# A change to a kernel

A Trainium2 kernel in raw Bass. Each change is traced through the code before it is run; then its result is given, and at the end why.

## The inputs

From the reference program:

~~~python
kernel_name = 'mk_xattn_ffn_d1_seqx_r8_0a059a'
~~~

The reference program's inputs, by name, type and shape:

~~~text
x: float32 [4, 256, 256]
ctx_1024: float32 [4, 256, 128]
L0_xattn_in_proj_w: float32 [256, 128]
L0_xattn_conv_w: float32 [256, 4]
L0_xattn_conv_b: float32 [256]
L0_xattn_x_proj_w: float32 [40, 256]
L0_xattn_dt_proj_w: float32 [256, 8]
L0_xattn_dt_proj_b: float32 [256]
L0_xattn_A_log: float32 [256, 16]
L0_xattn_D: float32 [256]
L0_ffn_Wg: float32 [256, 8]
L0_ffn_w1: float32 [8, 256, 1024]
L0_ffn_w2: float32 [8, 1024, 256]
~~~

## The kernel

This version passes the check below. Parts that the changes do not touch are left out, as marked.

~~~python
from contextlib import ExitStack
import numpy as np
import concourse.bass as bass
from concourse import mybir
F32 = mybir.dt.float32
F32R = mybir.dt.float32r
BF16 = mybir.dt.bfloat16
U32 = mybir.dt.uint32
ALU = mybir.AluOpType
ACT = mybir.ActivationFunctionType
AX = mybir.AxisListType
P = 128
B, L, DM = 4, 256, 256
DC = 128
DI, DS, TAPS, DR = 256, 16, 4, 8
EC = DI // P
T = B * L
TILES = T // P
BT = L // P
NE, TOPK, DFF = 8, 2, 1024
CAP = (5 * T * TOPK // NE + 3) // 4
SLOTS = NE * CAP
ET = (CAP + P - 1) // P
EROWS = [min(P, CAP - t * P) for t in range(ET)]
FC = DFF // P
KC = DM // P
ROW = DM + 2
# ... lines 28 to 34 stand in the diff
CEND = CBASE + BT * NE
NCONST = CEND + BT * NE
BC = 2 * DS
XPC = 2 * BC
WP = 4
FP = FC // WP
PAIRS = DS // 2
STEPS = B * PAIRS
DRING = 4
CASTS = 2
HRING = 3
SUMS = 2
SLOTS_DA = 2
W1_LATER = 4
EXP_SET = "natural_log_exp_and_others"
YBANK, CBANK, BBANK, WBANK, DABANK = 0, 1, 2, 3, 4
V0BANK = DABANK + 3
XBANK = [CBANK] + [BBANK] * (B - 1)
TOPAT = 2 * BT * NE
FAR = 8192.0
def c_bank(g):
    return WBANK if g == STEPS - 1 else CBANK
def cols(b):
    return slice(b * L, (b + 1) * L)
def tiles_of(b):
    return slice(b * BT, (b + 1) * BT)
def build(nc, x, ctx_t, inproj_t, xproj_t, dt_small, conv_w, chan, wg, w1, w2, consts, slot_numbers, sel,
          out):
    xe_dram = nc.dram_tensor("expert_rows", [SLOTS, ROW], F32, kind="Internal").ap()
    b_dram = nc.dram_tensor("b_rows", [B, DS, L], F32, kind="Internal").ap()
    with ExitStack() as ctx:
# ... lines 66 to 71 left out
        ch = sb("ch", [P, EC, NCH])
# ... lines 73 to 78 left out
        anegs = sb("anegs", [P, EC, DS])
# ... lines 80 to 104 left out
        slot = sb("slot", [P, TILES, TOPK])
        none0 = sb("none0", [P, BT])
        key = sb("key", [P, BT])
        sloti = sb("sloti", [P, TILES, TOPK], U32)
# ... lines 109 to 121 left out
        wdt = sm("wdt", [P, EC, DI])
        xnat = sm("xnat", [P, TILES, DM])
        zst = sm("zst", [P, TILES, DM])
        ctxs = sm("ctxs", [DC, T])
        xps = sm("xps", [P, EC, XPC])
# ... lines 127 to 129 left out
        sels = sm("sels", [XPC, BC], F32R)
        stack = sm("stack", [XPC, T], F32R)
        brow = sm("brow", [XPC, L])
        xnt = sm("xnt", [P, KC, BT * P])
        bsb = [sm(f"bsb{i}", [P, DS, L]) for i in range(2)]
        dbu = [sm(f"dbu{i}", [P, EC, 2, L]) for i in range(DRING)]
        h = [sm(f"h{i}", [P, EC, 2, L]) for i in range(HRING)]
        hc = [sm(f"hc{i}", [P, EC, 2, L]) for i in range(SUMS)]
        zs = w2raw
        conv0 = xnt
        spe, spl, spd, spt = [w1raw[:, i // 2, (i % 2) * EC * L:(i % 2 + 1) * EC * L].rearrange("p (c t) -> p c t", c=EC)
# ... lines 141 to 150 left out
        so_far = sb("so_far", [P, ET, DM])
        ps = ctx.enter_context(nc.psum_tensor("ps", [P, 8, 2 * L], F32))
        y = ps[:, YBANK, :].rearrange("p (t e) -> p t e", e=DI)
        def by_chunk(bank):
            return ps[:, bank, :].rearrange("p (c t) -> p c t", c=EC)
        def decays(r):
            return ps[:, DABANK + 2 * r:DABANK + 2 * r + 2, :]
        s = {n: ctx.enter_context(nc.semaphore(n)) for n in (
# ... lines 159 to 165 stand in the diff
            "oh_done pos_psum gates_done slots_done scattered0 scattered1 takes_done numbers_in meta_in "
            "w1hi_done w1lo_done w2hi_done w2lo_done xet_psum xthi_done xtlo_done meta_done "
            "h_psum hthi_done htlo_done o_psum o_done r_psum so_far_set so_far_in0 so_far_in1 so_far_in2 r_done res_out x1_out dve_step").split()}
        block = ctx.enter_context(nc.Block())
        @block.sync
        def _(sp):
            sp.dma_start(ctxs[:, cols(0)], ctx_t[:, cols(0)]).then_inc(s["ctx_in0"], 16)
            sp.dma_start(xps[:], xproj_t).then_inc(s["xps_in"], 16)
            sp.dma_start(xnat[:, tiles_of(0), :], x[:, tiles_of(0), :]).then_inc(s["x_in0"], 16)
            sp.dma_start(brow[0:XPC, 0:BC], sel).then_inc(s["sel_in"], 16)
            sp.dma_start(cst[:], consts).then_inc(s["small_in"], 16)
            sp.dma_start(wgs[:], wg).then_inc(s["small_in"], 16)
            sp.dma_start(ctxs[:, L:T], ctx_t[:, L:T]).then_inc(s["ctx_in"], 16)
            sp.dma_start(xnat[:, BT:TILES, :], x[:, BT:TILES, :]).then_inc(s["x_in"], 16)
            sp.dma_start(numbers[:], slot_numbers).then_inc(s["numbers_in"], 16)
            def spread_b(b):
                sp.wait_ge(s["brow_done"], b + 1)
                sp.dma_start(b_dram[b], brow[0:DS, :]).then_inc(s["brow_out"], 16)
# ... lines 184 to 186 left out
                for name, n0, n1 in (("b_lo_in", 0 if b else 2 * CASTS, PAIRS), ("b_hi_in", PAIRS, DS)):
                    sp.dma_start(bsb[b % 2][:, n0:n1, :], b_dram[b:b + 1, n0:n1, :].to_broadcast([P, n1 - n0, L])
                                 ).then_inc(s[name], 16)
            def x1_to_out(b):
                sp.wait_ge(s["x1_done"], b + 1)
                sp.dma_start(out[cols(b)].rearrange("(t p) d -> p t d", p=P), x1[:, tiles_of(b), :]
# ... lines 193 to 202 left out
            sp.wait_ge(s["delta_done"], EC * B)
# ... lines 204 to 238 left out
        def _(pool):
# ... lines 240 to 244 left out
            def z_rstd(n, tiles):
                pool.wait_ge(s["z_stats"], n)
                nc.gpsimd.tensor_scalar(vz[:, tiles], mvz[:, tiles, 1], EPS, None, ALU.add).then_inc(s["z_var"], 1)
                pool.wait_ge(s["z_var"], n)
                nc.gpsimd.tensor_tensor(rz[:, tiles], vz[:, tiles], nhalf[:, tiles], ALU.pow
                                        ).then_inc(s["z_rstd"], 1)
                pool.wait_ge(s["z_rstd"], n)
                nc.gpsimd.tensor_tensor(pmz[:, tiles], mvz[:, tiles, 0], rz[:, tiles], ALU.mult
                                        ).then_inc(s["z_mean"], 1)
                pool.wait_ge(s["z_mean"], n)
                nc.gpsimd.tensor_scalar(nmz[:, tiles], pmz[:, tiles], -1.0, None, ALU.mult
# ... lines 256 to 262 left out
            for c in range(EC):
                ins = nc.gpsimd.tensor_scalar(diagd[:, c, :], ident, ch[:, c, DSK:DSK + 1], None, ALU.mult)
            ins.then_inc(s["a_done"], 1)
            z_rstd(1, tiles_of(0))
# ... lines 267 to 270 left out
            def drive(j):
                b, p = divmod(j, PAIRS)
                pool.wait_ge(s["du_done"], b + 1)
# ... lines 274 to 279 left out
                nc.gpsimd.tensor_tensor(
                    dbu[j % DRING][:], du[:, :, None, cols(b)].to_broadcast([P, EC, 2, L]),
                    bsb[b % 2][:, None, 2 * p:2 * p + 2, :].to_broadcast([P, EC, 2, L]), ALU.mult
                ).then_inc(s["dbu_done"], 1)
            def softplus_d(b):
                pool.wait_ge(s["sp_exp"], b + 1)
                nc.gpsimd.tensor_scalar(spd, spe, 1.0, -1.0, ALU.add, ALU.add).then_inc(s["sp_d"], 1)
            def softplus_w(b):
                pool.wait_ge(s["sp_t"], b + 1)
                pool.wait_ge(s["sp_d"], b + 1)
                nc.gpsimd.tensor_tensor(spt, spt, spd, ALU.subtract).then_inc(s["sp_w"], 1)
            def softplus_delta(b):
                pool.wait_ge(s["sp_ln"], b + 1)
                pool.wait_ge(s["sp_w"], b + 1)
                nc.gpsimd.tensor_tensor(delta[:, :, cols(b)], spl, spt, ALU.add).then_inc(s["delta_done"], EC)
            def delta_u(b):
                pool.wait_ge(s["delta_done"], EC * (b + 1))
                nc.gpsimd.tensor_tensor(du[:, :, cols(b)], delta[:, :, cols(b)], u[:, :, cols(b)], ALU.mult
                                        ).then_inc(s["du_done"], 1)
            def add_x(b):
                pool.wait_ge(s["gate_done"], b + 1)
                nc.gpsimd.tensor_tensor(x1[:, tiles_of(b), :], x1[:, tiles_of(b), :], xnat[:, tiles_of(b), :], ALU.add
                                        ).then_inc(s["x1_done"], 1)
            def row_rstd(b):
                pool.wait_ge(s["ln_var"], b + 1)
                nc.gpsimd.tensor_scalar(vx[:, tiles_of(b)], mvx[:, tiles_of(b), 1], EPS, None, ALU.add
                                        ).then_inc(s["ln_eps"], 1)
                pool.wait_ge(s["ln_eps"], b + 1)
                nc.gpsimd.tensor_tensor(rx[:, tiles_of(b)], vx[:, tiles_of(b)], nhalf[:, tiles_of(b)], ALU.pow
                                        ).then_inc(s["ln_rstd"], 1)
            def send(b):
                pool.wait_ge(s["gates_done"], b + 1)
                pool.wait_ge(s["slots_done"], b + 1)
                for j in range(b * BT, (b + 1) * BT):
                    pool.wait_ge(s["xn_done"], j + 1)
                    for k in range(TOPK):
                        nc.gpsimd.indirect_dma_start(
                            xe_dram, bass.IndirectOffsetOnAxis(ap=sloti[:, j, k:k + 1], axis=0),
# ... lines 318 to 354 left out
            def fetch(e):
# ... lines 356 to 358 left out
                for t in range(ET):
                    nc.gpsimd.indirect_dma_start(
                        so_far[0:EROWS[t], t, :], None, out,
                        bass.IndirectOffsetOnAxis(ap=dst[0:EROWS[t], e * ET + t, :], axis=0),
                        bounds_check=T - 1, oob_is_err=False).then_inc(s[f"so_far_in{t}"], 16)
            def send_results(e):
                for t in range(ET):
                    pool.wait_ge(s["r_done"], ET * e + t + 1)
                    nc.gpsimd.indirect_dma_start(
                        out, bass.IndirectOffsetOnAxis(ap=dst[0:EROWS[t], e * ET + t, :], axis=0),
# ... lines 369 to 383 left out
        def _(act):
            act.dma_start(inps[:], inproj_t).then_inc(s["inp_in"], 16)
            act.dma_start(ch[:], chan).then_inc(s["ch_in"], 16)
# ... lines 387 to 389 left out
            def z_silu(tiles, scaled):
                act.wait_ge(s["z_scale"], scaled)
                for j in tiles:
                    ins = nc.scalar.activation(zs[:, j, :], xnat[:, j, :], ACT.Silu,
                                               bias=nmz[:, j:j + 1], scale=rz[:, j:j + 1])
                ins.then_inc(s["zs_done"], 1)
            def u_silu(b, bank):
                act.wait_ge(s["conv_psum"], b)
                for c in range(EC):
                    nc.scalar.activation(u[:, c, cols(b)], by_chunk(bank)[:, c, :], ACT.Silu,
                                         bias=ch[:, c, CB:CB + 1]).then_inc(s["u_done"], 1)
            def hi_rows(b):
                nc.scalar.activation(stack[:, cols(b)], ps[0:XPC, XBANK[b], 0:L], ACT.Copy).then_inc(s["hi_done"], 1)
            def b_rows(b):
                act.wait_ge(s["xp_psum"], b + 1)
                if b:
                    act.wait_ge(s["brow_out"], 16 * b)
                nc.scalar.activation(brow[0:DS, :], ps[0:DS, XBANK[b], 0:L], ACT.Copy).then_inc(s["brow_done"], 1)
            def decay_exps(b, bank):
# ... lines 409 to 415 stand in the diff
                act.wait_ge(s["sp_exp"], b + 1)
                nc.scalar.activation(spl, spe, ACT.Ln, bias=1.0).then_inc(s["sp_ln"], 1)
            def z_turned(b):
                act.wait_ge(s["zt_psum"], b + 1)
                nc.scalar.activation(zst[:, tiles_of(b), :], ps[:, WBANK, :].rearrange("p (j d) -> p j d", j=BT),
                                     ACT.Copy).then_inc(s["zt_done"], 1)
            def b_copy(j, bank):
                act.wait_ge(s["b_psum"], j + 1)
                nc.scalar.activation(bsb[0][:, 2 * j:2 * j + 2, :], by_chunk(bank), ACT.Copy
                                     ).then_inc(s["b_done"], 1)
            def decay(g):
                b, p = divmod(g, PAIRS)
                for c in range(EC):
# ... lines 429 to 432 left out
                    act.wait_ge(s["delta_done"], EC * b + c + 1)
                    for i in range(2):
                        n = 2 * p + i
                        ins = nc.scalar.activation(
                            decays(g % SLOTS_DA)[:, c, i * L + 1:(i + 1) * L],
                            delta[:, c, b * L + 1:(b + 1) * L],
                            ACT.Exp, scale=anegs[:, c, n:n + 1])
                    ins.then_inc(s["da_done"], 1)
            def x1_turned(b):
# ... lines 442 to 444 left out
                nc.scalar.activation(xnt[:], by_chunk(BBANK), ACT.Copy).then_inc(s["xt_done"], 1)
            def normalise(j):
                act.wait_ge(s["ln_scale"], j // BT + 1)
                nc.scalar.activation(xrow[:, j, :, 0:DM],
                                     x1[:, j:j + 1, :].to_broadcast([P, TOPK, DM]), ACT.Identity,
                                     bias=nmx[:, j:j + 1], scale=rx[:, j:j + 1]).then_inc(s["xn_done"], 1)
            def row_scales(b):
                act.wait_ge(s["ln_rstd"], b + 1)
                nc.scalar.activation(nrx[:, tiles_of(b)], rx[:, tiles_of(b)], ACT.Copy, scale=-1.0
                                     ).then_inc(s["ln_neg"], 1)
                act.wait_ge(s["ln_neg"], b + 1)
                for j in range(b * BT, (b + 1) * BT):
                    ins = nc.scalar.activation(nmx[:, j:j + 1], mvx[:, j, 0:1], ACT.Copy, scale=nrx[:, j:j + 1])
                ins.then_inc(s["ln_scale"], 1)
            def top_exp(b):
                act.wait_ge(s["oh_done"], b + 1)
                for j in range(b * BT, (b + 1) * BT):
                    ins = nc.scalar.activation(ntop[:, j:j + 1], top[:, j, 0:1], ACT.Copy, scale=nrx[:, j:j + 1])
                ins.then_inc(s["top_bias"], 1)
                act.wait_ge(s["top_bias"], b + 1)
                for j in range(b * BT, (b + 1) * BT):
                    ins = nc.scalar.activation(etop[:, j, :], top[:, j, :], ACT.Exp, bias=ntop[:, j:j + 1],
                                               scale=rx[:, j:j + 1])
                ins.then_inc(s["top_exp"], 1)
            def split_w1(e, m):
# ... lines 470 to 472 left out
                nc.scalar.activation(w1hi[:, :, fs], w1raw[:, :, fs], ACT.Copy
                                     ).then_inc(s["w1hi_done"], 1)
            act.wait_ge(s["wdt_psum"], 1)
            nc.scalar.activation(wdt[:], ps[:, YBANK, :].rearrange("p (k d) -> p k d", k=EC), ACT.Copy
                                 ).then_inc(s["wdt_done"], 1)
            act.wait_ge(s["ch_in"], 16)
            for c in range(EC):
                act.wait_ge(s["cv_done"], c + 1)
                nc.scalar.activation(u[:, c, cols(0)], conv0[:, c, :], ACT.Silu, bias=ch[:, c, CB:CB + 1]
# ... lines 482 to 491 stand in the diff
            hi_rows(0)
            b_copy(1, WBANK)
            act.wait_ge(s["a_neg"], 1)
            decay(0)
            decay(1)
            def silu_pieces(b, bank, tiles, scaled):
                nc.scalar.preload_act_table(ACT.Silu)
                u_silu(b, bank)
                z_silu(tiles, scaled)
                nc.scalar.preload_act_table_set(EXP_SET)
            for g in range(STEPS):
# ... lines 503 to 511 left out
                    silu_pieces(3, WBANK, range(3 * BT, TILES), 2)
                if nb < B:
                    if p == (1 if b else 2):
                        b_rows(nb)
                        hi_rows(nb)
                        decay_exps(nb, WBANK)
                        logs(nb)
                if b >= 1:
                    if p == (2 if b == B - 1 else 4):
# ... lines 521 to 533 stand in the diff
            for j in range((B - 1) * BT, TILES):
                normalise(j)
            top_exp(B - 1)
            def split_w2(e, m):
                fs = slice(m * FP, (m + 1) * FP)
                act.wait_ge(s["w2_in"], 16 * (e + 1))
                act.wait_ge(s["o_psum"], e)
                nc.scalar.activation(w2hi[:, fs, :], w2raw[:, fs, :], ACT.Copy).then_inc(s["w2hi_done"], 1)
            def rows_hi(e):
                act.wait_ge(s["xet_psum"], e + KC)
                nc.scalar.activation(xthi[:, :, bass.ds(e * CAP, CAP)], ps[:, 6:8, 0:CAP], ACT.Copy
# ... lines 545 to 548 left out
            def expert(e, first, last):
# ... lines 550 to 553 left out
                if not last:
# ... lines 555 to 557 left out
                if last:
                    for c in range(KC):
                        act.wait_ge(s["o_psum"], NE + c)
                        nc.scalar.activation(eot[:, c, :], ps[:, 4 + c, 0:CAP], ACT.Copy
                                             ).then_inc(s["o_done"], 1)
                else:
                    act.wait_ge(s["o_psum"], e + 1)
                    nc.scalar.activation(eot[:], ps[:, 4:6, 0:CAP], ACT.Copy).then_inc(s["o_done"], 1)
            for c in range(KC):
                act.wait_ge(s["xet_psum"], c + 1)
                nc.scalar.activation(xthi[:, c, 0:CAP], ps[:, 6 + c, 0:CAP], ACT.Copy
# ... lines 569 to 574 left out
        def _(pe):
            pe.wait_ge(s["ones_made"], 1)
            def keep_clock(n, bank):
                for _ in range(n):
                    nc.tensor.matmul(ps[:, bank, 0:P], onesf[:], onesf[:], start=True, stop=True)
            def x_proj(b, c, bank):
                return nc.tensor.matmul(ps[0:XPC, bank, 0:L], xps[:, c, :], u[:, c, cols(b)],
                                        start=(c == 0), stop=(c == EC - 1))
            def dt_bias(bank):
                for c in range(EC):
# ... lines 585 to 594 stand in the diff
                acc = by_chunk(bank)[:, c, :]
                for k in range(TAPS):
                    ins = nc.tensor.matmul(acc[:, k:L], cwb[:, TAPS - 1 - k, c * P:(c + 1) * P],
                                           ctxs[:, b * L:(b + 1) * L - k], start=(c == 0 and k == 0),
                                           stop=(k == TAPS - 1), skip_group_check=True)
                if c == EC - 1:
                    ins.then_inc(s["conv_psum"], 1)
            def z_turn(b):
                for n in range(2 * BT):
# ... lines 604 to 608 left out
            def b_cast(j, bank):
                for i in range(2):
                    n = 2 * j + i
                    for c in range(EC):
                        ins = nc.tensor.matmul(ps[:, bank, i * L:(i + 1) * L], xps[:, c, n:n + 1].to_broadcast([P, P]),
                                               u[:, c, cols(0)], start=(i == 0 and c == 0), stop=(c == EC - 1),
                                               skip_group_check=True)
                ins.then_inc(s["b_psum"], 1)
            def c_cast(g):
                b, p = divmod(g, PAIRS)
                pe.wait_ge(s["stack_done"], b + 1)
                if g == STEPS - 1:
                    pe.wait_ge(s["zt_done"], B)
                elif g:
                    pe.wait_ge(s["mult_done"], g)
                for i in range(2):
                    n = DS + 2 * p + i
                    ins = nc.tensor.matmul(ps[:, c_bank(g), i * L:(i + 1) * L], sels[:, n:n + 1].to_broadcast([XPC, P]),
                                           stack[:, cols(b)], start=(i == 0), stop=True, skip_group_check=True)
                ins.then_inc(s["c_psum"], 1)
            def open_sums(b):
                for t in range(BT):
                    for c in range(EC):
                        nc.tensor.matmul(y[:, t, c * P:(c + 1) * P],
                                         u[:, c, b * L + t * P:b * L + (t + 1) * P], diagd[:, c, :],
                                         start=(t == 0 and c == 0), stop=False, skip_group_check=True)
            def add_state(g, tiles):
                pe.wait_ge(s["mult_done"], g + 1)
                for t in tiles:
# ... lines 638 to 644 left out
            def turn(rows, first, last):
                for c in range(KC):
                    for t in range(BT):
                        ins = nc.tensor.matmul(
                            ps[:, BBANK, (2 * c + t) * P:(2 * c + t + 1) * P],
                            rows[:, t, c * P:(c + 1) * P], ident, start=(first and c == 0 and t == 0), stop=last,
                            is_transpose=True, skip_group_check=True)
                return ins
            def turn_x1(b):
                pe.wait_ge(s["x1_done"], b + 1)
                turn(x1[:, tiles_of(b), :], True, True).then_inc(s["xt_psum"], 1)
            def logits(b):
                pe.wait_ge(s["wg_done"], 1)
                pe.wait_ge(s["xt_done"], b + 1)
                for t in range(BT):
                    for c in range(KC):
                        ins = nc.tensor.matmul(ps[:, BBANK, t * NE:(t + 1) * NE],
# ... lines 662 to 665 left out
            def counts(b):
                pe.wait_ge(s["oh_done"], b + 1)
                before = ps[:, BBANK, 0:BT * NE].rearrange("p (t e) -> p t e", e=NE)
                nc.tensor.matmul(before, onesf[0:1, :], cst[0:1, CBASE:CBASE + BT * NE].rearrange("p (t e) -> p t e", e=NE),
                                 start=True, stop=False, skip_group_check=True)
                for k in range(TOPK):
                    last = nc.tensor.matmul(before, tri[:], oh[:, tiles_of(b), k, :], start=False, stop=False,
                                            skip_group_check=True)
                    for t in range(1, BT):
                        last = nc.tensor.matmul(before[:, t:BT, :], ones[:], oh[:, b * BT:(b + 1) * BT - t, k, :],
                                                start=False, stop=False, skip_group_check=True)
                    for j in range(b * BT):
                        last = nc.tensor.matmul(before, ones[:], oh[:, j:j + 1, k, :].to_broadcast([P, BT, NE]),
                                                start=False, stop=False, skip_group_check=True)
                last.then_inc(s["pos_psum"], 1)
            keep_clock(6, V0BANK)
            pe.wait_ge(s["inp_in"], 16)
            pe.wait_ge(s["ctx_in0"], 16)
# ... lines 684 to 699 stand in the diff
                    ins = x_proj(b, c, bank)
                ins.then_inc(s["xp_psum"], 1)
            pe.wait_ge(s["xps_in"], 16)
            b_cast(0, BBANK)
            project(0, XBANK[0])
            b_cast(1, WBANK)
            pe.wait_ge(s["ctx_in"], 16)
            pe.wait_ge(s["cw_done"], 1)
            conv(1, 0, YBANK)
            pe.wait_ge(s["sel_done"], 1)
            pe.wait_ge(s["brow_done"], 1)
            c_cast(0)
            conv(1, 1, YBANK)
            pe.wait_ge(s["small_in"], 32)
            pe.wait_ge(s["b_done"], 1)
            for c in range(KC):
                ins = nc.tensor.matmul(ps[:, BBANK, 0:NE], onesf[:], wgs[:, c, :], start=(c == 0),
                                       stop=(c == KC - 1))
            ins.then_inc(s["wg_psum"], 1)
            for g in range(STEPS):
# ... lines 720 to 734 stand in the diff
                        pe.wait_ge(s["u_done"], 2 * EC)
                    else:
                        pe.wait_ge(s["gate_done"], b)
                    open_sums(b)
                add_state(g, range(BT)).then_inc(s["ysum_done"], 1)
                if nb < B and p == (0 if b else 1):
                    pe.wait_ge(s["u_done"], EC * (nb + 1))
                    if b == 0:
                        pe.wait_ge(s["wg_done"], 1)
                        pe.wait_ge(s["b_done"], CASTS)
                    else:
                        pe.wait_ge(s["zt_done"], b)
                    if b >= 2:
                        pe.wait_ge(s["slots_done"], b - 1)
                    project(nb, XBANK[nb])
                    dt_bias(WBANK)
                    dt_part(nb, 0, WBANK)
                    dt_part(nb, 1, WBANK).then_inc(s["v_psum"], 1)
# ... lines 753 to 759 stand in the diff
                    elif nb < B:
                        pe.wait_ge(s["sp_t"], nb + 1)
# ... lines 762 to 767 stand in the diff
                        pe.wait_ge(s["brow_done"], nb + 1)
                    else:
                        pe.wait_ge(s["slots_done"], b - 1)
                    turn_x1(b - 1)
            def place_rows(c):
                for t in range(ET):
                    nc.tensor.matmul(ps[:, 6 + c, t * P:t * P + EROWS[t]],
                                     xe[0:EROWS[t], t, c * P:(c + 1) * P],
                                     cst[0:EROWS[t], CID:CID + EROWS[t]], start=(t == 0), stop=False,
                                     skip_group_check=True)
            pe.wait_ge(s["scan_done"], SLOTS_DA + STEPS)
            keep_clock(4, DABANK)
            pe.wait_ge(s["gate_done"], B)
            turn(zst[:, tiles_of(B - 1), :], False, True).then_inc(s["xt_psum"], 1)
            keep_clock(3, DABANK)
# ... lines 783 to 793 stand in the diff
                return nc.tensor.matmul(out_, lo_a, hi_b, start=False, stop=stop)
            def turn_rows(e):
                pe.wait_ge(s["xe_in"], 32 * (e + 1))
                for c in range(KC):
                    for t in range(ET):
                        ins = nc.tensor.transpose(ps[:, 6 + c, t * P:t * P + EROWS[t]],
                                                  xe[0:EROWS[t], t, c * P:(c + 1) * P],
                                                  cst[0:EROWS[t], CID:CID + EROWS[t]])
# ... lines 802 to 809 left out
            def expert(e, first, last):
# ... lines 811 to 815 left out
                if first:
# ... lines 817 to 828 left out
                for f in range(4 if first else 0, FC):
# ... lines 830 to 837 left out
                    if f == 1 and not first:
                        pe.wait_ge(s["o_done"], e)
                        turn_results(e - 1).then_inc(s["r_psum"], 1)
                if not last and not first:
# ... lines 842 to 847 left out
                for c in range(KC if last else 1):
                    for f in range(FC):
                        if first and f == 4:
# ... lines 851 to 855 left out
                        if last:
                            ins = out_part(f, c)
                        else:
                            for cc in range(KC):
                                ins = out_part(f, cc)
                    ins.then_inc(s["o_psum"], 1)
            for c in range(KC):
                for t in range(BT):
                    pe.wait_ge(s["takes_done"], t + 1)
                    pe.wait_ge(s["xn_done"], (B - 1) * BT + t + 1)
                    ins = nc.tensor.matmul(ps[:, 6 + c, 0:CAP], xrow[:, (B - 1) * BT + t, 0, c * P:(c + 1) * P],
# ... lines 867 to 872 stand in the diff
            expert(NE - 1, False, True)
            pe.wait_ge(s["r_done"], ET * (NE - 1))
            for c in range(KC):
                pe.wait_ge(s["o_done"], NE + c)
                ins = turn_results(NE - 1, [c])
            ins.then_inc(s["r_psum"], 1)
        @block.vector
        def _(dve):
# ... lines 881 to 885 left out
            def open_slot(r):
                nc.vector.memset(decays(r).rearrange("p b (n t) -> p b n t", t=L)[:, :, :, 0:1], 0.0
                                 ).then_inc(s["scan_done"], 1)
            def z_stats(tiles):
                for j in tiles:
                    ins = nc.vector.bn_stats(stats[:, j, :], xnat[:, j, :])
                return ins
            def z_variance(tiles, ins):
                link(ins)
                for j in tiles:
                    ins = nc.vector.bn_aggr(mvz[:, j, :], stats[:, j, :])
                ins.then_inc(s["z_stats"], 1)
            def lo_rows(b):
                dve.wait_ge(s["hi_done"], b + 1)
                dve.wait_ge(s["brow_done"], b + 1)
                nc.vector.tensor_tensor(stack[BC:2 * BC, cols(b)], ps[BC:2 * BC, XBANK[b], 0:L],
                                        stack[BC:2 * BC, cols(b)].bitcast(F32), ALU.subtract
                                        ).then_inc(s["stack_done"], 1)
            def softplus_t(b, bank):
                dve.wait_ge(s["sp_exp"], b + 1)
                if b:
                    dve.wait_ge(s["delta_done"], EC * b)
                nc.vector.scalar_tensor_tensor(out=spt, in0=by_chunk(bank), scalar=0.0, in1=spe,
                                               op0=ALU.max, op1=ALU.add).then_inc(s["sp_t"], 1)
# ... lines 910 to 912 left out
            for k, c, steps in ((0, 0, 0), (0, 1, 0), (1, 0, 1), (2, 0, 3), (1, 1, 2), (3, 0, 4), (2, 1, 5), (3, 1, 6)):
                bank = (WBANK, CBANK)[c]
                tap = ch[:, c, CONVW + TAPS - 1 - k:CONVW + TAPS - k]
                if k == 0:
                    ins = nc.vector.tensor_scalar(conv0[:, c, :], ps[:, bank, 0:L], tap, None, ALU.mult)
                else:
                    dve.wait_ge(s["cv_step"], steps)
                    ins = nc.vector.scalar_tensor_tensor(
                        out=conv0[:, c, k:L], in0=ps[:, bank, 0:L - k], scalar=tap, in1=conv0[:, c, k:L],
                        op0=ALU.mult, op1=ALU.add)
                ins.then_inc(s["cv_done" if k == TAPS - 1 else "cv_step"], 1)
            dve.wait_ge(s["x_in0"], 16)
# ... lines 925 to 933 stand in the diff
            dve.wait_ge(s["sp_w"], 1)
            dve.wait_ge(s["sp_ln"], 1)
            for c in range(EC):
                nc.vector.tensor_tensor(delta[:, c, cols(0)], spl[:, c, :], spt[:, c, :], ALU.add
                                        ).then_inc(s["delta_done"], 1)
            open_slot(1)
            dve.wait_ge(s["delta_done"], EC)
            nc.vector.tensor_tensor(du[:, :, cols(0)], delta[:, :, cols(0)], u[:, :, cols(0)], ALU.mult
                                    ).then_inc(s["du_done"], 1)
            dve.wait_ge(s["du_done"], 1)
            dve.wait_ge(s["b_done"], 1)
            nc.vector.tensor_tensor(
                dbu[0][:], du[:, :, None, cols(0)].to_broadcast([P, EC, 2, L]),
                bsb[0][:, None, 0:2, :].to_broadcast([P, EC, 2, L]), ALU.mult).then_inc(s["first_dbu"], 1)
            def scan(g):
                if g:
# ... lines 950 to 954 left out
                for c in range(EC):
                    dve.wait_ge(s["da_done"], EC * g + c + 1)
                    nc.vector.tensor_tensor_scan(h[g % HRING][:, c].rearrange("p n t -> p (n t)"),
                                                 decays(g % SLOTS_DA)[:, c, :],
                                                 dbu[g % DRING][:, c].rearrange("p n t -> p (n t)"), 0.0,
                                                 ALU.mult, ALU.add).then_inc(s["scan_done" if c else "half_done"], 1)
            def mult(g):
# ... lines 962 to 965 left out
                nc.vector.tensor_tensor(hc[g % SUMS][:].rearrange("p c n t -> p c (n t)"),
                                        h[g % HRING][:].rearrange("p c n t -> p c (n t)"),
                                        ps[:, c_bank(g):c_bank(g) + 1, :].to_broadcast([P, EC, 2 * L]),
                                        ALU.mult).then_inc(s["mult_done"], 1)
            def gate_y(b):
                dve.wait_ge(s["zt_done"], b + 1)
                dve.wait_ge(s["ysum_done"], PAIRS * (b + 1))
                rows = (zst if b == B - 1 else x1)[:, tiles_of(b), :]
                nc.vector.tensor_tensor(rows, y[:], zst[:, tiles_of(b), :], ALU.mult).then_inc(s["gate_done"], 1)
# ... lines 975 to 984 left out
            def choose(b):
                tiles = tiles_of(b)
                js = range(b * BT, (b + 1) * BT)
                dve.wait_ge(s["lg_psum"], b + 1)
                def lg(j):
                    return ps[:, BBANK, (j % BT) * NE:(j % BT + 1) * NE]
# ... lines 991 to 993 left out
                topi = ps[:, BBANK, TOPAT:TOPAT + BT * NE].bitcast(U32).rearrange("p (t e) -> p t e", e=NE)
# ... lines 995 to 997 left out
                nc.vector.tensor_tensor(
                    oh[:, tiles, :, :],
# ... lines 1000 to 1002 left out
            def find_key(b):
                dve.wait_ge(s["oh_done"], b + 1)
                link(nc.vector.tensor_tensor(none0[:], oh[:, tiles_of(b), 0, 0], oh[:, tiles_of(b), 1, 0], ALU.add))
                link(nc.vector.tensor_scalar(none0[:], none0[:], -FAR, FAR, ALU.mult, ALU.add))
                dve.wait_ge(s["pos_psum"], b + 1)
                at = ps[:, BBANK, 0:BT * NE].rearrange("p (t e) -> p t e", e=NE)
                link(nc.vector.tensor_tensor(key[:], at[:, :, 0], none0[:], ALU.add))
# ... lines 1010 to 1013 left out
            def place(b):
                tiles = tiles_of(b)
                dve.wait_ge(s["pos_psum"], b + 1)
                at = ps[:, BBANK, 0:BT * NE].rearrange("p (t e) -> p t e", e=NE)
                link(nc.vector.tensor_tensor(over[:], at, cst[:, CEND:CEND + BT * NE].rearrange("p (t e) -> p t e", e=NE),
                                             ALU.is_ge))
                link(nc.vector.scalar_tensor_tensor(out=place_of[:], in0=over[:], scalar=DROPPED, in1=at,
                                                    op0=ALU.mult, op1=ALU.add))
# ... lines 1022 to 1029 stand in the diff
                nc.vector.tensor_tensor(xrow[:, tiles, :, DM], etop[:, tiles, 0:TOPK],
                                        rsum[:, tiles, None].to_broadcast([P, BT, TOPK]), ALU.mult
                                        ).then_inc(s["gates_done"], 1)
            def low_w1(e, m):
                fs = slice(m * FP * P, (m + 1) * FP * P)
                dve.wait_ge(s["w1hi_done"], WP * e + m + 1)
                nc.vector.tensor_tensor(w1lo[:, :, fs], w1raw[:, :, fs], w1hi[:, :, fs].bitcast(F32),
                                        ALU.subtract).then_inc(s["w1lo_done"], 1)
            scan(0)
            lo_rows(0)
            for g in range(STEPS):
                b, p = divmod(g, PAIRS)
                if g + 1 < STEPS:
                    scan(g + 1)
# ... lines 1044 to 1050 stand in the diff
                if b == 0:
                    if p == 0:
                        dve.wait_ge(s["wg_psum"], 1)
                        nc.vector.scalar_tensor_tensor(
                            out=wgs[:], in0=ps[:, BBANK:BBANK + 1, 0:NE].to_broadcast([P, KC, NE]), scalar=-1.0 / DM,
                            in1=wgs[:], op0=ALU.mult, op1=ALU.add).then_inc(s["wg_done"], 1)
                    if p == 1:
                        dve.wait_ge(s["x_in"], 16)
                    if p in (1, 2, 3):
                        ins = z_stats(range(2 * p, 2 * p + 2))
                    if p == 3:
                        z_variance(range(BT, TILES), ins)
                if b >= 1:
                    if p == 0:
# ... lines 1065 to 1074 stand in the diff
            nc.vector.tensor_tensor(x1[:, tiles_of(last), :], zst[:, tiles_of(last), :], xnat[:, tiles_of(last), :],
                                    ALU.add).then_inc(s["x1_done"], 1)
            variance(last, row_stats(last))
# ... lines 1078 to 1083 stand in the diff
                else:
                    dve.wait_ge(s["xe_in"], 32 * (e + 1))
                for t0, t1, rows in ((0, 2, P), (2, 3, EROWS[2])):
                    tiles = bass.ds(e * ET + t0, t1 - t0)
                    two = meta0[0:rows, t0:t1, :] if first else xe[0:rows, t0:t1, DM:ROW]
                    nc.vector.tensor_copy(gates[0:rows, tiles, :], two[:, :, 0:1])
                    nc.vector.tensor_copy(dst[0:rows, tiles, :], two[:, :, 1:2]
                                          ).then_inc(s["meta_done"], 1)
            def rows_lo(e):
# ... lines 1093 to 1101 left out
            def gated_rows(e):
                dve.wait_ge(s["r_psum"], e + 1)
                for t in range(ET):
                    dve.wait_ge(s[f"so_far_in{t}"], 16 * (e + 1))
                    rows = slice(0, EROWS[t])
                    nc.vector.scalar_tensor_tensor(
                        out=eo[rows, t, :], in0=ps[rows, 6 + t // 2, (t % 2) * DM:(t % 2 + 1) * DM],
                        scalar=gates[rows, bass.ds(e * ET + t, 1), 0], in1=so_far[rows, t, :],
                        op0=ALU.mult, op1=ALU.add).then_inc(s["r_done"], 1)
            def expert(e, first, last):
                for f in range(FC):
                    hidden_lo(e, f)
                    if f == 3 and not first:
                        gated_rows(e - 1)
                    if last and f in (5, 6):
# ... lines 1117 to 1122 left out
                if first:
                    metas(0, True)
                if not last:
# ... lines 1126 to 1137 left out
            gated_rows(NE - 1)
def kernel(x, ctx_1024, L0_xattn_in_proj_w, L0_xattn_conv_w, L0_xattn_conv_b, L0_xattn_x_proj_w,
           L0_xattn_dt_proj_w, L0_xattn_dt_proj_b, L0_xattn_A_log, L0_xattn_D, L0_ffn_Wg, L0_ffn_w1,
           L0_ffn_w2):
    from concourse import bacc
    from concourse.bass_utils import run_bass_kernel_spmd
    def by_chunk(a):
        a = np.asarray(a)
# ... lines 1146 to 1152 stand in the diff
    dt_small[0, 2 * DI:] = np.asarray(L0_xattn_dt_proj_b)
    consts = np.zeros((P, NCONST), np.float32)
    consts[:, CID:CID + P] = np.eye(P)
    consts[:, CTRI:CTRI + P] = np.triu(np.ones((P, P)), 1)
    for j in range(TILES):
        consts[:, CDST + j] = j * P + np.arange(P)
    consts[:, CIOTA:CIOTA + NE] = np.arange(NE)
    consts[:, CBASE:CEND] = np.tile(CAP * np.arange(NE), BT)
    consts[:, CEND:NCONST] = np.tile(CAP * np.arange(1, NE + 1), BT)
    arrays = {
        "x": by_chunk(np.asarray(x).reshape(T, DM)),
        "ctx_t": np.asarray(ctx_1024).reshape(T, DC).T,
        "inproj_t": np.asarray(L0_xattn_in_proj_w).T,
        "xproj_t": by_chunk(np.concatenate([x_proj[:, DR:]] * 2, axis=1)),
        "dt_small": dt_small,
        "conv_w": np.asarray(L0_xattn_conv_w).reshape(DI, TAPS).T,
        "chan": by_chunk(chan),
        "wg": by_chunk(L0_ffn_Wg),
# ... lines 1171 to 1174 left out
        "sel": np.tile(np.eye(BC, dtype=np.float32), (2, 1)),
    }
    nc = bacc.Bacc("TRN2", target_bir_lowering=False, num_devices=1)
    ins, feed = {}, {}
# ... lines 1179 to 1181 left out
        ins[name] = nc.dram_tensor("in_" + name, a.shape, mybir.dt.from_np(a.dtype), kind="ExternalInput").ap()
# ... lines 1183 to 1185 left out
    return r.results[0]["out"].reshape(B, L, DM)
~~~

## The check

Each version is built for the chip and then run in the instruction-level simulator with its race detector on. The run must end, and the outputs must be finite and agree with the reference within bounds. A version can fail by a data race, a semaphore race, a deadlock, NaN or inf, wrong values, a read of memory that it has not written, or a refusal by the build. The simulator fills memory that was never written with NaN and refuses most reads of bytes that still belong to an earlier tile.

## Change 1, to the kernel above

~~~diff
--- before.py
+++ after.py
@@ -28,7 +28,8 @@
 DROPPED = 8192.0
 EPS = 1e-5
 CB, DSK, CONVW, ALOG = 0, 1, 2, 2 + TAPS
-NCH = ALOG + DS
+DTB = ALOG + DS
+NCH = DTB + 1
 CID, CTRI, CDST = 0, P, 2 * P
 CIOTA = CDST + TILES
 CBASE = CIOTA + NE
@@ -159,7 +160,7 @@
             "ones_made ctx_in0 ctx_in inp_in dts_in xps_in x_in0 x_in small_in sel_in sel_done w1_in w2_in xe_in fill_made xe_filled "
             "cw_in ch_in cw_done a_done const_done xe0_psum wdt_psum wdt_done cv_step cv_done conv_psum u_done "
             "xp_psum hi_done brow_done brow_out b_lo_in b_hi_in stack_done v_psum "
-            "sp_abs sp_exp sp_ln sp_d sp_t sp_w delta_done du_done a_exp a_neg "
+            "sp_abs sp_relu sp_exp sp_ln sp_d sp_t sp_w delta_done du_done a_exp a_neg "
             "z_stats z_var z_rstd z_mean z_scale zs_done zt_psum zt_done wg_psum wg_done "
             "b_psum b_done c_psum da_done half_done scan_done dbu_done first_dbu mult_done ysum_done "
             "gate_done x1_done ln_var ln_eps ln_rstd ln_neg ln_scale xn_done xt_psum xt_done lg_psum top_bias top_exp "
@@ -409,7 +410,12 @@
                 act.wait_ge(s["v_psum"], b + 1)
                 if b:
                     act.wait_ge(s["delta_done"], EC * b)
-                nc.scalar.activation(spe, by_chunk(bank), ACT.Abs).then_inc(s["sp_abs"], 1)
+                    ins = nc.scalar.activation(spe, by_chunk(bank), ACT.Abs)
+                else:
+                    for c in range(EC):
+                        ins = nc.scalar.activation(spe[:, c, :], by_chunk(bank)[:, c, :], ACT.Abs,
+                                                   bias=ch[:, c, DTB:DTB + 1])
+                ins.then_inc(s["sp_abs"], 1)
                 act.wait_ge(s["sp_abs"], b + 1)
                 nc.scalar.activation(spe, spe, ACT.Exp, scale=-1.0).then_inc(s["sp_exp"], 1)
             def logs(b):
@@ -482,10 +488,10 @@
                                      ).then_inc(s["u_done"], 1)
             nc.scalar.preload_act_table_set(EXP_SET)
             nc.scalar.activation(anegs[:], ch[:, :, ALOG:ALOG + DS], ACT.Exp).then_inc(s["a_exp"], 1)
+            act.wait_ge(s["sel_in"], 16)
+            nc.scalar.activation(sels[:], brow[0:XPC, 0:BC], ACT.Copy).then_inc(s["sel_done"], 1)
             decay_exps(0, V0BANK)
             logs(0)
-            act.wait_ge(s["sel_in"], 16)
-            nc.scalar.activation(sels[:], brow[0:XPC, 0:BC], ACT.Copy).then_inc(s["sel_done"], 1)
             b_copy(0, BBANK)
             act.wait_ge(s["sel_done"], 1)
             b_rows(0)
@@ -521,13 +527,14 @@
                         x1_turned(b - 1)
                     if p == (3 if b == B - 1 else 5):
                         row_scales(b - 1)
-                        top_exp(b - 1)
                         for j in range((b - 1) * BT, b * BT):
                             normalise(j)
+                    if p == (4 if b == B - 1 else 6):
+                        top_exp(b - 1)
                 if b == B - 1 and p == 5:
                     for m in range(WP):
                         split_w1(0, m)
-                if p == (7 if b < B - 2 else 6):
+                if p == (7, 7, 6, 2)[b]:
                     z_turned(b)
             x1_turned(B - 1)
             row_scales(B - 1)
@@ -585,10 +592,10 @@
                     nc.tensor.matmul(by_chunk(bank)[:, c, :], dts[0:1, 2 * DI + c * P:2 * DI + (c + 1) * P],
                                      onesf[0:1, 0:1].to_broadcast([1, L]), start=(c == 0), stop=False,
                                      skip_group_check=True)
-            def dt_part(b, k, bank):
+            def dt_part(b, k, bank, first=False):
                 for c in range(EC):
                     ins = nc.tensor.matmul(by_chunk(bank)[:, c, :], wdt[:, k, c * P:(c + 1) * P],
-                                           u[:, k, cols(b)], start=False, stop=(k == EC - 1),
+                                           u[:, k, cols(b)], start=(first and c == 0), stop=(k == EC - 1),
                                            skip_group_check=True)
                 return ins
             def conv(b, c, bank):
@@ -684,16 +691,17 @@
             for c, bank in ((0, WBANK), (1, CBANK)):
                 nc.tensor.matmul(ps[:, bank, 0:L], inps[:, c * P:(c + 1) * P], ctxs[:, cols(0)],
                                  start=True, stop=True).then_inc(s["xe0_psum"], 1)
+            keep_clock(2, BBANK)
             pe.wait_ge(s["dts_in"], 16)
             for k in range(EC):
                 ins = nc.tensor.matmul(ps[:, YBANK, k * DI:(k + 1) * DI], dts[:, DI + k * P:DI + (k + 1) * P],
                                        dts[:, 0:DI], start=(k == 0), stop=True, skip_group_check=True)
             ins.then_inc(s["wdt_psum"], 1)
-            dt_bias(V0BANK)
+            keep_clock(6, BBANK)
             pe.wait_ge(s["wdt_done"], 1)
             for k in range(EC):
                 pe.wait_ge(s["u_done"], k + 1)
-                ins = dt_part(0, k, V0BANK)
+                ins = dt_part(0, k, V0BANK, k == 0)
             ins.then_inc(s["v_psum"], 1)
             def project(b, bank):
                 for c in range(EC):
@@ -720,15 +728,12 @@
                 b, p = divmod(g, PAIRS)
                 nb = b + 1
                 if b >= 1:
-                    if p == (2 if b == B - 1 else 4):
+                    if p == (3 if b == B - 1 else 5):
                         logits(b - 1)
-                    if p == (3 if b == B - 1 else 5):
+                    if p == (4 if b == B - 1 else 6):
                         counts(b - 1)
                 if g + 1 < STEPS:
                     c_cast(g + 1)
-                else:
-                    pe.wait_ge(s["slots_done"], B - 1)
-                    turn(xnat[:, tiles_of(B - 1), :], True, False)
                 if p == 0:
                     if b == 0:
                         pe.wait_ge(s["a_done"], 1)
@@ -753,7 +758,7 @@
                 if b + 2 < B and p in (3, 4):
                     pe.wait_ge(s["sp_t"], nb + 1)
                     conv(b + 2, p - 3, WBANK)
-                if p == (6 if b + 2 < B else 5):
+                if p == (6, 6, 5, 1)[b]:
                     pe.wait_ge(s["zs_done"], (1, 2, 2, 3)[b])
                     if b + 2 < B:
                         pe.wait_ge(s["u_done"], EC * (b + 3))
@@ -762,6 +767,9 @@
                     else:
                         pe.wait_ge(s["zt_done"], b)
                     z_turn(b)
+                if b == B - 1 and p == 5:
+                    pe.wait_ge(s["slots_done"], B - 1)
+                    turn(xnat[:, tiles_of(B - 1), :], True, False)
                 if b >= 1 and p == (1 if b == B - 1 else 3):
                     if nb < B:
                         pe.wait_ge(s["stack_done"], nb + 1)
@@ -783,11 +791,8 @@
             logits(B - 1)
             pe.wait_ge(s["xe_in"], 32)
             place_rows(0)
-            keep_clock(4, DABANK)
             counts(B - 1)
             place_rows(1)
-            pe.wait_ge(s["slots_done"], B)
-            pe.wait_ge(s["zt_done"], B)
             def split_mm(out_, hi_a, lo_a, hi_b, lo_b, start, stop):
                 nc.tensor.matmul(out_, hi_a, hi_b, start=start, stop=False)
                 nc.tensor.matmul(out_, hi_a, lo_b, start=False, stop=False)
@@ -867,6 +872,7 @@
                                            takes[:, t, :], start=False, stop=(t == BT - 1),
                                            skip_group_check=True)
                 ins.then_inc(s["xet_psum"], 1)
+            pe.wait_ge(s["slots_done"], B)
             expert(0, True, False)
             with pe.Fori(1, NE - 1) as e:
                 expert(e, False, False)
@@ -925,9 +931,14 @@
             z_variance(range(BT), z_stats(range(BT)))
             dve.wait_ge(s["a_exp"], 1)
             nc.vector.tensor_scalar(anegs[:], anegs[:], -1.0, None, ALU.mult).then_inc(s["a_neg"], 1)
+            dve.wait_ge(s["v_psum"], 1)
+            for c in range(EC):
+                nc.vector.tensor_scalar(spt[:, c, :], by_chunk(V0BANK)[:, c, :], ch[:, c, DTB:DTB + 1], 0.0,
+                                        ALU.add, ALU.max).then_inc(s["sp_relu"], 1)
             dve.wait_ge(s["sp_exp"], 1)
             nc.vector.tensor_scalar(spd, spe, 1.0, -1.0, ALU.add, ALU.add).then_inc(s["sp_d"], 1)
-            softplus_t(0, V0BANK)
+            dve.wait_ge(s["sp_relu"], EC)
+            nc.vector.tensor_tensor(spt, spt, spe, ALU.add).then_inc(s["sp_t"], 1)
             dve.wait_ge(s["sp_d"], 1)
             dve.wait_ge(s["sp_t"], 1)
             nc.vector.tensor_tensor(spt, spt, spd, ALU.subtract).then_inc(s["sp_w"], 1)
@@ -1022,8 +1033,10 @@
                 link(nc.vector.tensor_tensor(ohc[:, tiles, :, :], oh[:, tiles, :, :],
                                              place_of[:, :, None, :].to_broadcast([P, BT, TOPK, NE]), ALU.mult))
                 link(nc.vector.tensor_reduce(slot[:, tiles, :], ohc[:, tiles, :, :], AX.X, ALU.add))
+                nc.vector.tensor_copy(sloti[:, tiles, :], slot[:, tiles, :]).then_inc(s["slots_done"], 1)
+            def weigh(b):
+                tiles = tiles_of(b)
                 dve.wait_ge(s["top_exp"], b + 1)
-                nc.vector.tensor_copy(sloti[:, tiles, :], slot[:, tiles, :]).then_inc(s["slots_done"], 1)
                 link(nc.vector.tensor_reduce(rsum[:, tiles], etop[:, tiles, :], AX.X, ALU.add))
                 link(nc.vector.reciprocal(rsum[:, tiles], rsum[:, tiles]))
                 dve.wait_ge(s["const_done"], 1)
@@ -1044,7 +1057,7 @@
                 mult(g)
                 nb = b + 1
                 if nb < B:
-                    if p == (1 if b else 2):
+                    if p == 2:
                         lo_rows(nb)
                     if p == (2 if b else 3):
                         softplus_t(nb, WBANK)
@@ -1065,10 +1078,12 @@
                         gate_y(b - 1)
                     if p == (1 if b == B - 1 else 2):
                         variance(b - 1, row_stats(b - 1))
-                    if p == (2 if b == B - 1 else 4):
+                    if p == (3 if b == B - 1 else 5):
                         choose(b - 1)
                     if p == (4 if b == B - 1 else 6):
                         place(b - 1)
+                    if p == (5 if b == B - 1 else 7):
+                        weigh(b - 1)
             last = B - 1
             gate_y(last)
             dve.wait_ge(s["gate_done"], B)
@@ -1078,6 +1093,7 @@
             choose(last)
             find_key(last)
             place(last)
+            weigh(last)
             def metas(e, first):
                 if first:
                     dve.wait_ge(s["meta_in"], 32)
@@ -1146,7 +1162,7 @@
         return a.reshape(a.shape[0] // P, P, -1).transpose(1, 0, 2)
     x_proj = np.asarray(L0_xattn_x_proj_w).T
     chan = np.concatenate([np.asarray(a).reshape(DI, -1) for a in (
-        L0_xattn_conv_b, L0_xattn_D, L0_xattn_conv_w, L0_xattn_A_log)], axis=1)
+        L0_xattn_conv_b, L0_xattn_D, L0_xattn_conv_w, L0_xattn_A_log, L0_xattn_dt_proj_b)], axis=1)
     dt_small = np.zeros((DR, 3 * DI), np.float32)
     dt_small[:, 0:DI] = np.asarray(L0_xattn_dt_proj_w).T
     dt_small[:, DI:2 * DI] = np.asarray(L0_xattn_x_proj_w)[0:DR]
~~~

### Trace

1. Hunks in order.
- `DTB` = 22, `NCH` 22→23: one more `ch` column, filled by the last hunk with `dt_proj_b`.
- New semaphore `sp_relu`.
- `decay_exps(0)`: two Abs, one per chunk, with bias `ch[:, c, DTB]`, reading `V0BANK` = 4+3 = bank 7.
- ACT: the `sels` copy moves ahead of `decay_exps(0)`.
- ACT loop: `top_exp` one step later, `z_turned(3)` from p=6 to p=2.
- `dt_part` gains `first`.
- PE prologue: `keep_clock` on `BBANK` (2), `dt_bias(V0BANK)` removed.
- PE loop: `logits` and `counts` one step later, xnat `turn` from g=31 to b=3 p=5, `z_turn(3)` from p=5 to p=1.
- PE tail: `keep_clock(4)` and the `zt_done` wait removed, the `slots_done` ≥ B wait moved down.
- DVE prologue: two new `tensor_scalar` from bank 7 into `spt`, then an add, in place of `softplus_t(0)`.
- `place` split into `place` and `weigh`.
- DVE loop: `lo_rows` at p=2 always, `choose` later, `weigh` added.

2. The new column. `chan` is 1+1+4+16+1 = 23 wide, equal to `NCH`. ACT has `act.wait_ge(s["ch_in"], 16)` before its use. DVE already reads `ch` taps, and its `a_exp` wait follows ACT's `ch_in` wait. A [128,1] fp32 bias and a pointer scalar are both legal operands.

3. Accumulation in bank 7 without `dt_bias`. The order is (k0,c0) with start, (k0,c1), (k1,c0), (k1,c1).
- The first clears the bits of the whole bank, over the ones `keep_clock(6, V0BANK)` left.
- (k0,c1) writes columns 256..511 onto clear bits and overwrites.
- k=1 adds to both halves.
The sum is correct, and the bias now enters as |v+b| on ACT and max(v+b,0) on DVE, the same softplus.

4. Who reads bank 7 after `v_psum` = 1?
- Before the change, ACT's Abs read `by_chunk(bank)` after `act.wait_ge(s["v_psum"], b + 1)`. DVE's `softplus_t(0, V0BANK)` began with `dve.wait_ge(s["sp_exp"], b + 1)`. `sp_exp` follows `sp_abs`, so the DVE read came after ACT had finished with the bank. That wait leaves with the removed call.
- After the change, DVE runs `dve.wait_ge(s["v_psum"], 1)` and then at once `tensor_scalar(spt[:, c, :], by_chunk(V0BANK)[:, c, :], ...)` for c = 0, 1.
- The line `dve.wait_ge(s["sp_exp"], 1)` stands after these two reads.
- ACT waits on the same `v_psum` ≥ 1 and reads the same chunks.

5. Does any other edge order the two readers?
- DVE's earlier waits are `x_in0` and `a_exp`. ACT increments `a_exp` before `decay_exps(0)`, so it says nothing about the Abs.
- `cv_done` orders ACT's Silu after DVE's convolution, which lies before the new reads on DVE.
- ACT's waits before the Abs are `sel_in` and `v_psum`, and for b=0 the `delta_done` wait is skipped.
- The only waiter on `sp_relu` is DVE itself.
- `by_chunk(7)` puts both chunks in one 2 KiB bank (512 fp32), on all 128 partitions, so every quadrant is shared.
The Trainium skill's page "PSUM — Partial Sum Buffer" states that two engines on the same bank and quadrant at once raise a collision, a ScalarE read against a VectorE read included, whether or not the columns differ. Both engines are released by one increment, so the accesses are unordered on every schedule and likely to overlap in time. This is a PSUM bank conflict, early in the prologue.

6. The rest of the DVE prologue.
- The add `spt + spe` waits `sp_relu` ≥ 2, and `sp_exp` ≥ 1 stands before it.
- `sp_relu` goes 0→1→2 once.
- DVE's `open_slot(1)` writes `decays(1)`, banks 6 and 7, after the `sp_w` and `sp_ln` waits, so all bank 7 reads are complete by then.

7. `keep_clock` on bank 2. Only PE touches the bank until `b_cast(0, BBANK)`, whose first matmul has start. Matmuls complete in program order, and `b_copy(0)` waits `b_psum` ≥ 1. The moved `sels` copy keeps its `sel_in` wait, and `b_rows(0)` still stands behind `act.wait_ge(s["sel_done"], 1)`.

8. Bank 2 in the loop, at b=1 and b=2.
- `project(nb)` at p=0, ACT `b_rows` and `hi_rows` at p=1.
- DVE `lo_rows` at p=2, waiting `hi_done` and `brow_done`.
- `turn_x1` at p=3 waits `stack_done` ≥ nb+1.
- `logits` at p=5 waits `xt_done`, and `choose` waits `lg_psum`.
- `counts` at p=6 waits `oh_done`, and `place` waits `pos_psum`.
- At b=2, `project(3)` waits `slots_done` ≥ 1, which `place(0)` gives at the end of its `link` chain.
Does dropping the `top_exp` wait from `place` matter? `top_exp` reads `top`, whose allocation and writer are left out. It writes `etop`, and `weigh` keeps the wait before reading it.

9. A cycle at p=6, b=1?
- PE order: `counts(0)` needs `oh_done` from `choose(0)`, which DVE issues in iteration p=5 after `mult(13)`.
- `mult(13)` needs `c_cast(13)`, issued in PE iteration p=4.
- `choose(0)` needs `logits(0)`, at the head of PE iteration p=5, which needs `x1_turned(0)` from ACT p=4.
- ACT `top_exp(0)` at p=6 waits `oh_done` ≥ 1. DVE before that needs `scan(14)`, whose `decay(14)` is placed by ACT lines that are left out.
The relation is the same as before, with `choose` one step ahead rather than in the same step, so the slack grows and the printed lines show no cycle.

10. b=3.
- `z_turn(3)` at p=1 waits `zs_done` ≥ 3 and `zt_done` ≥ 3. `silu_pieces(3, ...)` precedes it, since `project(3)` at b=2 needs `u_done` ≥ 8 from the same call.
- `z_turned(3)` at ACT p=2 writes `zst` tiles 6 and 7.
- `c_cast(31)` still waits `zt_done` ≥ 4 before writing `WBANK`, which covers the wait removed from the tail.
- The xnat `turn` at p=5 waits `slots_done` ≥ 3 from `place(2)` at DVE p=4, which needs `counts(2)` at PE p=4, earlier in PE order.
- Nothing printed starts bank 2 again before the tail `turn(zst..., False, True)`.

11. The tail. The `takes` matmuls write banks 6 and 7 while `place(3)` reads bank 2, a different bank. `expert(0)` stands behind `pe.wait_ge(s["slots_done"], B)`. `send(b)` waits both `gates_done` and `slots_done`, so the split of `place` is covered.

12. Weighing. The reschedules in steps 8 to 11 close on printed waits, with some lines unseen. The fault of steps 4 and 5 is present on every schedule and is met first: ACT's Abs and DVE's `tensor_scalar` both read bank 7 with only `v_psum` ≥ 1 before them. The remaining doubt is whether the detector counts a read against a read as a conflict; if it does not, the version may pass. The forecast is a data race in the form of a PSUM bank conflict.

Verdict before the run: it fails with a data race (chance of passing: 22 in 100).

### Result

The version failed with a data race.

~~~text
PsumBankConflict: PSUM bank conflict (core 0): DVE READ(ps) and the earlier Activation READ(ps) both use PSUM bank 7, partitions 0-31, and nothing orders them: the earlier instruction is Activation instruction #11 and engine DVE is only synchronized with Activation instructions through #8.
Prior Instruction I-741 : ACT Activation out=[dt.float32@w1raw_set+256:[[2048, 128], [1, 256]]] in=[dt.float32@ps_set+3840:[[4096, 128], [1, 256]], dt.float32@ch_set+45:[[46, 128], [1, 1]], 1, 0] func=ActivationFunctionType.Abs  update:S[sp_abs]++1
Current Instruction I-2545 : DVE TensorScalarPtr wait:S[v_psum]>=1 out=[dt.float32@w1raw_set+1536:[[2048, 128], [1, 256]]] in=[dt.float32@ps_set+3584:[[4096, 128], [1, 256]], dt.float32@ch_set+22:[[46, 128], [1, 1]], 0] op0=AluOpType.add reverse0=False op1=AluOpType.max reverse1=False apply_transpose=False is_tensor_scalar_addr=False is_scalar_tensor_tensor=False is_tensor_tensor_scan=False negate_second_output=False  update:S[sp_relu]++1
~~~

## Trying a fix

Steps 4 and 5 found this. The message's Activation #11, I-741, is the c = 1 Abs (`ps_set+3840`, `ch_set+45`); I-2545 is DVE's c = 0 `tensor_scalar` (`ps_set+3584`, `ch_set+22`). Both need only `v_psum` ≥ 1. DVE must wait for `sp_abs`, which the last Abs increments.

~~~diff
--- before.py
+++ after.py
@@ -932,5 +932,5 @@
             dve.wait_ge(s["a_exp"], 1)
             nc.vector.tensor_scalar(anegs[:], anegs[:], -1.0, None, ALU.mult).then_inc(s["a_neg"], 1)
-            dve.wait_ge(s["v_psum"], 1)
+            dve.wait_ge(s["sp_abs"], 1)
             for c in range(EC):
                 nc.vector.tensor_scalar(spt[:, c, :], by_chunk(V0BANK)[:, c, :], ch[:, c, DTB:DTB + 1], 0.0,
~~~

`sp_abs` ≥ 1 orders both DVE reads of bank 7 after both Abs, and through ACT's `v_psum` wait after the matmuls. ACT's Exp then works on `spe` while DVE writes `spt`, so they share no bytes. The second `sp_abs` increment follows `delta_done` ≥ 2, which DVE gives later, so no semaphore race or cycle arises. The remaining risk is a hidden fault in the moved loop steps, whose neighbours are partly left out. Chance of passing: 86 in 100.

The patched version passed the check.

The run confirms that waiting for `sp_abs` ≥ 1 removes the conflict and that no second fault follows in the check; the patched version was not run on a chip. The patch cures the fault. It gives up the overlap of DVE's two reads with the Abs pair, but not with ACT's Exp. "DVE must wait for `sp_abs`" is too strong: waiting for `sp_exp` ≥ 1 before the reads would also order them.

## Why change 1 failed

The deciding rule is on the Trainium skill's page "PSUM — Partial Sum Buffer": two engines must not access one bank and quadrant at once, even two readers of disjoint columns. Before the change, the wait for `sp_exp` ≥ 1, which stood both ahead of the call `softplus_t(0, V0BANK)` and in it, protected the DVE read; the new reads stand ahead of the one that is left. By the same page, a chip would be harmed where the reads overlap in time: status 1004 and mostly wrong read data (not run).

The trace in hindsight. Steps 4 and 5 decided it, by the real cause. The lists of waits in step 5 are incomplete: DVE also waits for `cv_step`, and ACT for `wdt_psum`, `ch_in` and `cv_done`. None of these orders the reads of bank 7.

Step 9 is false in "one step ahead rather than in the same step, so the slack grows". At b=1, `choose` went from p=4 to 5, and `top_exp` and `counts` from p=5 to 6, so the gap is one step before and after.

The message settles the doubt of step 12: a read against a read counts. Steps 8, 9 and 10 rested partly on left-out lines (the writer of `top`, the placing of `decay` and `silu_pieces`). The trace named no second fault, and the patched version met none in the check.

To carry over. When an inlined PSUM read replaces a helper call, list the waits the helper carried and check that the read is still ordered against every other engine's access to that bank and quadrant. A shared wait on the producing matmul does not order two readers, even on disjoint columns.
